# A change to a kernel

A Trainium2 kernel in raw Bass. Each change is traced through the code before it is run; then its result is given, and at the end why.

## The inputs

The reference program's inputs, by name, type and shape:

~~~text
L0_attn_inputs: float32 [8, 2048, 512]
L0_attn_W_rkv: float32 [512, 1536]
L0_attn_b_rkv: float32 [1536]
L0_attn_W_o: float32 [512, 512]
L0_attn_b_o: float32 [512]
L0_attn_nu_log: float32 [512]
L0_attn_gamma_log: float32 [512]
L0_ffn_W_r: float32 [512, 512]
L0_ffn_W_k: float32 [512, 512]
L0_ffn_W_v: float32 [512, 512]
L0_ffn_mu_r: float32 [512]
L0_ffn_mu_k: float32 [512]
~~~

## The kernel

This version passes the check below. Parts that the changes do not touch are left out, as marked.

~~~python
import math
from contextlib import ExitStack
import concourse.bass as bass
from concourse import mybir
F32 = mybir.dt.float32
F32R = mybir.dt.float32r
ALU = mybir.AluOpType
ACT = mybir.ActivationFunctionType
P = 128
H = 512
NC = H // P
TB = 512
NT = TB // P
HALF = TB // 2
HT = NT // 2
NH = 2
EPS_LN = 1e-5
EPS_DEN = 1e-6
class Step:
    def __init__(self, per_batch, s=None, batch=None, j=0, blocks=0):
        self.per_batch, self.batch, self.blocks = per_batch, batch, blocks
        self.s = s if batch is None else j
    def back(self, n):
        return Step(self.per_batch, self.s - n if self.batch is None else None, self.batch, self.s - n, self.blocks)
    def exists(self):
        return self.batch is not None or 0 <= self.s < self.blocks
    def first_of_batch(self):
        return self.s % self.per_batch == 0
    def odd(self):
        return self.s % 2
    def block(self):
        return self.s if self.batch is None else self.batch * self.per_batch + self.s
    def count(self, per_step, n):
        if self.batch is None:
            v = per_step * self.s + n
            return v if v > 0 else None
        return self.batch * (per_step * self.per_batch) + (per_step * self.s + n)
# ... lines 38 to 45 stand in the diff
    return [n for n, (what, _, i) in enumerate(SLOTS) if what == name and i == index][0]
def program(nc, xT, x, w_rkv, w_o, w_r, w_k, w_v, b_rkv, b_o, nu_log, gamma_log, mu_r, mu_k, out, seq):
    tokens = x.shape[0]
    blocks = tokens // TB
    per_batch = seq // TB
    batches = blocks // per_batch
    assert len(SLOTS) % NBANK == 0 and (3 * NC) % NBANK == 0 and per_batch % 2 == 0
    x_rows = x.rearrange("(n p) h -> n p h", p=P)
    out_rows = out.rearrange("(n p) h -> n p h", p=P)
    with ExitStack() as ctx:
        def sb(name, shape, dt=F32):
            return ctx.enter_context(nc.sbuf_tensor(name, shape, dt))
        def sem(name):
            return ctx.enter_context(nc.semaphore(name))
        def split(name, shape):
            hi = sb(name + "_hi", shape, F32R)
            value = sb(name + "_f", shape, F32)
            size = 4 * math.prod(shape[1:])
            lo = nc.alloc_sbuf_tensor_at(name + "_lo", shape, F32R, offset=nc.sbuf_base - size)
            return hi, lo, value
        wrkv_hi, wrkv_lo, wrkv_f = split("wrkv", [P, NC, 3, NC, P])
        wo_hi, wo_lo, wo_f = split("wo", [P, NC, H])
        wr_hi, wr_lo, wr_f = split("wr", [P, NC, H])
        wk_hi, wk_lo, wk_f = split("wk", [P, NC, H])
# ... lines 70 to 85 stand in the diff
        b_sb = sb("b_sb", [P, 3, NC])
        vecs = sb("vecs", [P, 4, NC])
        neg_br = sb("neg_br", [P, NC])
        nu = sb("nu", [P, NC])
        lam = sb("lam", [P, NC])
        ngsum = sb("ngsum", [P, NC])
        gamma = sb("gamma", [P, NC])
        om_mu = sb("om_mu", [P, 2, NC])
# ... lines 94 to 99 left out
        rstd = sb("rstd", [P, 2, NT])
        shift = sb("shift", [P, 2, NT])
        zero = sb("zero", [P, NC, 1])
        bankA = [ctx.enter_context(nc.psum_tensor(f"bankA{i}", [P, TB], F32)) for i in range(NBANK)]
# ... lines 104 to 111 stand in the diff
        w_hi_made, w_lo_made, wv_halved = sem("w_hi_made"), sem("w_lo_made"), sem("wv_halved")
        s_small, s_bo = sem("vectors_loaded"), sem("bo_loaded")
        s_const = sem("constants_made")
        s_actc = sem("act_constants")
        s_dvec = sem("dve_constants")
        s_id = sem("identity_made")
        s_col0 = sem("previous_column")
# ... lines 119 to 125 stand in the diff
        xk_hi_made, xk_lo_made = sem("xk_hi_made"), sem("xk_lo_made")
        xr_hi_made, xr_lo_made = sem("xr_hi_made"), sem("xr_lo_made")
        ka_hi_made, ka_lo_made = sem("ka_hi_made"), sem("ka_lo_made")
        key_exp, gate_exp, gate_plus1 = sem("key_exp"), sem("gate_exp"), sem("gate_plus1")
        kv_made, u2_scanned, u2_saved, den_made = sem("kv_made"), sem("u2_scanned"), sem("u2_saved"), sem("den_made")
        scale_made, rec_made = sem("scale_made"), sem("rec_made")
        u1_scanned, u1_saved, num_made, att_made = sem("u1_scanned"), sem("u1_saved"), sem("num_made"), sem("att_made")
        sum_begun, z_made = sem("sum_begun"), sem("z_made")
        columns_written = sem("columns_written")
        ln_stats = [sem(f"ln{i}_stats") for i in (1, 2)]
        ln_mean = [sem(f"ln{i}_mean") for i in (1, 2)]
        ln_var = [sem(f"ln{i}_var") for i in (1, 2)]
        ln_rstd = [sem(f"ln{i}_rstd") for i in (1, 2)]
        ln_negated = [sem(f"ln{i}_negated") for i in (1, 2)]
        ln_shift = [sem(f"ln{i}_shift") for i in (1, 2)]
        zT_copied, xk_scaled, xr_scaled = sem("zT_copied"), sem("xk_scaled"), sem("xr_scaled")
# ... lines 142 to 149 stand in the diff
            at = s if n >= 0 else s.back(1)
            what, back, i = SLOTS[n % len(SLOTS)]
            wait(eng, taken[what], at.back(back).count(NT, i + 1))
        pieces = [(0, slice(which, which + 1)) for which in range(3)] + [(c, slice(0, 3)) for c in range(1, NC)]
        w_A = [(wrkv_hi[:, c, n], wrkv_lo[:, c, n], wrkv_f[:, c, n], w_rkv[:, c, n]) for c, n in pieces]
# ... lines 155 to 160 stand in the diff
                step(Step(per_batch, s=s, blocks=blocks))
            with eng.Fori(1, batches) as batch:
                for j in range(-1, per_batch - 1):
                    step(Step(per_batch, batch=batch, j=j, blocks=blocks))
# ... lines 165 to 167 left out
        block = ctx.enter_context(nc.Block())
        @block.sync
        def _(sp):
            def load(piece, loaded):
                _, _, value, source = piece
# ... lines 173 to 178 left out
            sp.dma_start(b_sb[:], b_rkv).then_inc(s_small, 16)
            for i, v in enumerate((nu_log, gamma_log, mu_r, mu_k)):
                sp.dma_start(vecs[:, i], v).then_inc(s_small, 16)
            for i in range(3, len(w_A)):
                load(w_A[i], wA_loaded[i])
            sp.dma_start(bo[:], b_o).then_inc(s_bo, 16)
            for i in range(len(w_rest)):
# ... lines 186 to 215 stand in the diff
            for tile in range(NT):
                sp.wait_ge(stored[tile], 16 * blocks)
        @block.gpsimd
        def _(pool):
            pool.memset(zT[:, :, 0:1], 0.0).then_inc(s_col0, 1)
# ... lines 221 to 223 left out
            pool.memset(ident[:], 0.0).then_inc(s_id, 1)
            pool.wait_ge(s_id, 1)
            pool.affine_select(out=ident[:], in_=ident[:], compare_op=ALU.not_equal, fill=1.0,
# ... lines 227 to 233 stand in the diff
                wait(pool, rec_made, s.count(NC, c + 1))
                pool.tensor_tensor(att_f[:, c], att_f[:, c], gate[:, c % 2], ALU.mult).then_inc(att_made, 1)
            def att_low(s, c):
                wait(pool, att_hi_made, s.count(NC, c + 1))
                pool.tensor_tensor(att_lo[:, c], att_f[:, c], att_hi[:, c], ALU.subtract).then_inc(att_lo_made, 1)
            def inverse_std(s, which, half):
                tiles = slice(HT * half, HT * half + HT)
                wait(pool, ln_mean[which], s.count(NT, HT * half + HT))
                pool.tensor_tensor(ve[:, which, tiles], mv[:, which, tiles, 1], eps_ln[:], ALU.add)\
                    .then_inc(ln_var[which], 1)
                pool.tensor_tensor(shift[:, which, tiles], zero[:, 0:HT, 0], mv[:, which, tiles, 0], ALU.subtract)\
                    .then_inc(ln_negated[which], 1)
                wait(pool, ln_var[which], s.count(NH, half + 1))
                pool.tensor_tensor(rstd[:, which, tiles], ve[:, which, tiles], half_pow[:], ALU.pow)\
                    .then_inc(ln_rstd[which], 1)
                wait(pool, ln_negated[which], s.count(NH, half + 1))
# ... lines 250 to 265 stand in the diff
                if s2.exists():
                    residual(s2, 1)
                if s1.exists():
                    inverse_std(s1, 0, 0)
                if s2.exists():
                    inverse_std(s2, 1, 1)
                if s1.exists():
                    inverse_std(s1, 0, 1)
                att(s, 0)
# ... lines 275 to 307 stand in the diff
                residual(s.back(2), 1)
                inverse_std(s.back(2), 1, 1)
            steps(pool, step, last_block, last_half)
        @block.scalar
        def _(act):
            def x_high(s):
                for c in range(NC):
                    wait(act, x_loaded[c], s.count(16, 16))
                    wait(act, r_ready, s.back(1).count(NC, NC))
                    act.activation(x_hi[:, c], x_f[:, c], ACT.Copy).then_inc(x_hi_made, 1)
            def weight_A_high(i):
                hi, _, value, _ = w_A[i]
                act.wait_ge(wA_loaded[i], 16)
                act.activation(hi, value, ACT.Copy).then_inc(wA_hi_made, 1)
            def weight_high(i):
                hi, _, value, _ = w_rest[i]
                act.wait_ge(w_loaded[i], 16)
                if i == W_V:
                    act.activation(value, value, ACT.Copy, scale=GATE_SCALE).then_inc(wv_halved, 1)
                    act.wait_ge(wv_halved, 1)
                act.activation(hi, value, ACT.Copy).then_inc(w_hi_made, 1)
# ... lines 329 to 333 left out
            def exp_gate(s, c):
                wait(act, r_ready, s.count(NC, c + 1))
                wait(act, att_made, s.count(NC, c - 1))
                act.activation(gate[:, c % 2], bankA[(3 * c + 2) % NBANK][:], ACT.Exp, bias=neg_br[:, c:c + 1],
                               scale=-1.0).then_inc(gate_exp, 1)
                wait(act, gate_exp, s.count(NC, c + 1))
                act.activation(gate[:, c % 2], gate[:, c % 2], ACT.Copy, bias=1.0).then_inc(gate_plus1, 1)
# ... lines 341 to 398 stand in the diff
            weight_A_high(2)
            act.wait_ge(s_small, 80)
            act.activation(nu[:], vecs[:, 0], ACT.Exp).then_inc(s_actc, 1)
            act.wait_ge(s_actc, 1)
            act.activation(lam[:], nu[:], ACT.Exp, scale=-1.0).then_inc(s_actc, 1)
            weight_A_high(3)
            act.wait_ge(s_dvec, 1)
            act.activation(gamma[:], ngsum[:], ACT.Exp).then_inc(s_actc, 1)
            weight_A_high(4)
# ... lines 408 to 478 stand in the diff
            def weight_A_low(i):
                hi, lo, value, _ = w_A[i]
                dve.wait_ge(wA_hi_made, i + 1)
                dve.tensor_tensor(lo, value, hi, ALU.subtract).then_inc(wA_lo_made, 1)
            def x_low(s):
                for c in range(NC):
                    wait(dve, x_hi_made, s.count(NC, c + 1))
                    dve.tensor_tensor(x_lo[:, c], x_f[:, c], x_hi[:, c], ALU.subtract).then_inc(x_lo_made, 1)
# ... lines 487 to 536 left out
            def statistics(s, which, half, rows, made):
                for i in range(HT):
                    tile = HT * half + i
                    wait(dve, made, s.count(NT, tile + 1))
                    dve.bn_stats(st[:, which, tile], rows(tile)).then_inc(ln_stats[which], 1)
                wait(dve, ln_stats[which], s.count(NT, HT * half + HT))
                dve.memset(held[:], 0.0)
                for i in range(HT):
                    tile = HT * half + i
# ... lines 546 to 638 stand in the diff
            def project(s, c, which):
                n = 3 * c + which
                m = n - NBANK
# ... lines 642 to 644 left out
                bank = bankA[n % NBANK]
                if s.batch is None and s.s == 0:
                    pe.wait_ge(wA_lo_made, which + 1 if c == 0 else 3 + c)
                for h in range(NC):
# ... lines 649 to 656 left out
                    last = pe.matmul(bank[:], w_lo, x_hi[:, h], start=False, stop=(h == NC - 1))
                last.then_inc((k_ready, v_ready, r_ready)[which], 1)
            def rows_product(s, name, index, a_hi, a_lo, tokens_at, w_hi, w_lo, begun=False):
                bank = psum_of(name, index)
                for c in range(NC):
                    hi, lo = a_hi[:, c, tokens_at:tokens_at + P], a_lo[:, c, tokens_at:tokens_at + P]
                    pe.matmul(bank[:], hi, w_hi[:, c], start=(c == 0 and not begun), stop=False, skip_group_check=begun)
                    pe.matmul(bank[:], hi, w_lo[:, c], start=False, stop=False, skip_group_check=begun)
                    last = pe.matmul(bank[:], lo, w_hi[:, c], start=False, stop=(c == NC - 1), skip_group_check=begun)
                last.then_inc(ready[name], 1)
            def attention_out(s, half, run):
                for tile in range(HT * half, HT * half + HT):
                    wait(pe, sum_begun, s.count(NT, tile + 1))
# ... lines 670 to 763 stand in the diff
    import concourse.bacc as bacc
    from concourse.bass_utils import run_bass_kernel_spmd
    x = np.asarray(inputs["L0_attn_inputs"])
    B, L, Hx = x.shape
    tokens = B * L
    rows = x.reshape(tokens, Hx)
# ... lines 770 to 798 left out
~~~

## The check

Each version is built for the chip and then run in the instruction-level simulator with its race detector on. The run must end, and the outputs must be finite and agree with the reference within bounds. A version can fail by a data race, a semaphore race, a deadlock, NaN or inf, wrong values, a read of memory that it has not written, or a refusal by the build. The simulator fills memory that was never written with NaN and refuses most reads of bytes that still belong to an earlier tile. The race detector takes semaphore waits and drains, with what follows from them, as order. Queue order serves between TensorE's matmuls and transposes, except in the row-tile case below; on another engine it does not order a compute instruction's write after an earlier compute instruction's read, whatever the distance. It also counts as data races, when nothing orders them, two engines on one PSUM bank and 32-partition quadrant, reads included; two matmuls from different row tiles of one tiling mode into one bank and quadrant; and two Pool instructions in which different Q7 cores both read or both write the same 16 partitions, the cores being counted from each operand's start partition. A wait on an engine's compute instruction covers its earlier compute instructions. Most reads of SBUF or PSUM bytes last written under another tensor's name are refused, padding included.

## Change 1, to the kernel above

~~~diff
--- before.py
+++ after.py
@@ -38,8 +38,8 @@
 def wait(eng, sem, value):
     if value is not None:
         eng.wait_ge(sem, value)
-OTHERS = [("V", 2, 2, 2), ("WO", 1, 0, 4), ("T", 1, 0, 2), ("T", 1, 2, 2), ("R", 1, 0, 2),
-          ("K", 1, 0, 2), ("V", 1, 0, 2), ("R", 1, 2, 2), ("K", 1, 2, 2)]
+OTHERS = [("WO", 1, 0, 4), ("T", 1, 0, 4), ("K", 1, 0, 4), ("R", 1, 0, 2), ("V", 1, 0, 2), ("R", 1, 2, 2),
+          ("V", 1, 2, 2)]
 SLOTS = [(name, back, first + i) for name, back, first, n in OTHERS for i in range(n)]
 NBANK = 4
 def slot_of(name, index):
@@ -70,16 +70,17 @@
         wv_hi, wv_lo, wv_f = split("wv", [P, NC, H])
         x_hi, x_lo, x_f = split("x", [P, NC, TB])
         att_hi, att_lo, att_f = split("att", [P, NC, TB])
-        xk_hi, xk_lo, xk_f = split("xk", [P, NC, HALF])
+        xk_hi, xk_lo, xk_f = split("xk", [P, NC, TB])
+        ka_hi, ka_lo, ka_f = xk_hi, xk_lo, xk_f
         xr_hi, xr_lo, xr_f = split("xr", [P, NC, HALF])
-        ka_hi, ka_lo, ka_f = split("ka", [P, NC, HALF])
-        y = sb("y", [P, 6, H])
-        t = sb("t", [P, NT, H])
+        y = sb("y", [P, HT, H])
+        z = sb("z", [P, NT, H])
+        t = sb("t", [P, HT, H])
         gate = sb("gate", [P, 2, TB])
         key = sb("key", [P, 2, TB])
         kv = sb("kv", [P, TB])
         u2 = sb("u2", [P, TB])
-        zT = sb("zT", [P, NC, HALF + 1])
+        zT = sb("zT", [P, NC, TB + 1])
         bo = sb("bo", [P, H])
         ident = sb("ident", [P, P])
         carry = sb("carry", [P, 2, NC])
@@ -104,8 +105,6 @@
         bankB = [ctx.enter_context(nc.psum_tensor(f"bankB{i}", [P, 512], F32)) for i in range(NBANK)]
         def psum_of(name, index):
             return bankB[slot_of(name, index) % NBANK]
-        def y_slot(s, tile):
-            return tile if tile < HT else tile + HT * s.odd()
         wA_loaded = [sem(f"wA_loaded{i}") for i in range(6)]
         wA_hi_made, wA_lo_made = sem("wA_hi_made"), sem("wA_lo_made")
         w_loaded = [sem(f"w_loaded{i}") for i in range(4)]
@@ -119,7 +118,7 @@
         k_ready, v_ready, r_ready = sem("k_ready"), sem("v_ready"), sem("r_ready")
         ready = {n: sem(n + "_ready") for n in ("WO", "T", "R", "K", "V")}
         x_loaded = [sem(f"x_loaded{c}") for c in range(NC)]
-        y_loaded = [sem(f"y_loaded{i}") for i in range(NT)]
+        y_loaded = [sem(f"y_loaded{i}") for i in range(HT)]
         stored = [sem(f"stored{i}") for i in range(NT)]
         x_hi_made, x_lo_made = sem("x_hi_made"), sem("x_lo_made")
         att_hi_made, att_lo_made = sem("att_hi_made"), sem("att_lo_made")
@@ -142,8 +141,6 @@
         xk_made, xr_made = sem("xk_made"), sem("xr_made")
         tanh_made, relu_made, sq_made = sem("tanh_made"), sem("relu_made"), sem("sq_made")
         o_made, y2_made, out_made = sem("o_made"), sem("y2_made"), sem("out_made")
-        def r_and_k(run, for_r, for_k):
-            return (for_r, for_k) if run.exists() else (for_k, for_r)
         taken = {"V": o_made, "WO": z_made, "T": zT_copied, "R": tanh_made, "K": relu_made}
         def bank_free(eng, s, name, index):
             n = slot_of(name, index) - NBANK
@@ -155,6 +152,7 @@
         w_rest = [(wo_hi[:], wo_lo[:], wo_f[:], w_o), (wr_hi[:], wr_lo[:], wr_f[:], w_r),
                   (wk_hi[:], wk_lo[:], wk_f[:], w_k), (wv_hi[:], wv_lo[:], wv_f[:], w_v)]
         W_WO, W_R, W_K, W_V = range(4)
+        W_LOWS = (W_WO, W_K, W_R, W_V)
         GATE_SCALE = 0.5
         def steps(eng, step, last_block, last_half):
             for s in range(per_batch - 1):
@@ -186,30 +184,34 @@
                 load(w_rest[i], w_loaded[i])
             def store(s, half):
                 for i in range(HT):
-                    wait(sp, out_made, s.count(NT, HT * half + i + 1))
-                    sp.dma_start(out_rows[s.block() * NT + (HT * half + i)], t[:, HT * half + i])\
-                        .then_inc(stored[HT * half + i], 16)
-            def load_rows(s, half, user):
+                    tile = HT * half + i
+                    wait(sp, out_made, s.count(NT, tile + 1))
+                    sp.dma_start(out_rows[s.block() * NT + tile], z[:, tile]).then_inc(stored[tile], 16)
+            def load_rows(s, half):
                 for i in range(HT):
                     tile = HT * half + i
-                    wait(sp, y2_made, user.count(NT, tile + 1))
-                    sp.dma_start(y[:, y_slot(s, tile)], x_rows[s.block() * NT + tile]).then_inc(y_loaded[tile], 16)
+                    wait(sp, sum_begun, s.count(NT, tile - 1))
+                    sp.dma_start(y[:, i], x_rows[s.block() * NT + tile]).then_inc(y_loaded[i], 16)
             def load_xT(s):
                 wait(sp, r_ready, s.back(1).count(NC, NC))
                 for c in range(NC):
                     sp.dma_start(x_f[:, c], xT[s.block(), :, c]).then_inc(x_loaded[c], 16)
             def step(s):
-                if s.back(2).exists():
-                    store(s.back(2), 1)
-                load_rows(s, 1, s.back(2))
+                s1, s2 = s.back(1), s.back(2)
+                if s1.exists():
+                    load_rows(s1, 1)
+                if s2.exists():
+                    store(s2, 1)
+                load_rows(s, 0)
                 if s.back(-1).exists():
                     load_xT(s.back(-1))
-                load_rows(s, 0, s.back(1))
-                if s.back(1).exists():
-                    store(s.back(1), 0)
+                if s1.exists():
+                    store(s1, 0)
             def last_block(s):
-                store(s.back(2), 1)
-                store(s.back(1), 0)
+                s1, s2 = s.back(1), s.back(2)
+                load_rows(s1, 1)
+                store(s2, 1)
+                store(s1, 0)
             def last_half(s):
                 store(s.back(2), 1)
             steps(sp, step, last_block, last_half)
@@ -227,7 +229,7 @@
                                base=0, pattern=[[-1, P]], channel_multiplier=1).then_inc(s_id, 1)
             def weight_low(i):
                 hi, lo, value, _ = w_rest[i]
-                pool.wait_ge(w_hi_made, i + 1)
+                pool.wait_ge(w_hi_made, W_LOWS.index(i) + 1)
                 pool.tensor_tensor(lo, value, hi, ALU.subtract).then_inc(w_lo_made, 1)
             def att(s, c):
                 wait(pool, num_made, s.count(NC, c + 1))
@@ -250,16 +252,18 @@
                 wait(pool, ln_rstd[which], s.count(NH, half + 1))
                 pool.tensor_tensor(shift[:, which, tiles], shift[:, which, tiles], rstd[:, which, tiles], ALU.mult)\
                     .then_inc(ln_shift[which], 1)
-            def mixed_low(s, half, run):
-                for lo, f, hi, hi_made, lo_made in r_and_k(run, (xr_lo, xr_f, xr_hi, xr_hi_made, xr_lo_made),
-                                                           (xk_lo, xk_f, xk_hi, xk_hi_made, xk_lo_made)):
-                    wait(pool, hi_made, s.count(NH, half + 1))
-                    pool.tensor_tensor(lo[:], f[:], hi[:], ALU.subtract).then_inc(lo_made, 1)
+            def mixed_keys_low(s):
+                for c in range(NC):
+                    wait(pool, xk_hi_made, s.count(NC, c + 1))
+                    pool.tensor_tensor(xk_lo[:, c], xk_f[:, c], xk_hi[:, c], ALU.subtract).then_inc(xk_lo_made, 1)
+            def mixed_gate_low(s, half):
+                wait(pool, xr_hi_made, s.count(NH, half + 1))
+                pool.tensor_tensor(xr_lo[:], xr_f[:], xr_hi[:], ALU.subtract).then_inc(xr_lo_made, 1)
             def residual(s, half):
                 for i in range(HT):
                     tile = HT * half + i
                     wait(pool, o_made, s.count(NT, tile + 1))
-                    pool.tensor_tensor(t[:, tile], t[:, tile], y[:, y_slot(s, tile)], ALU.add).then_inc(y2_made, 1)
+                    pool.tensor_tensor(z[:, tile], t[:, i], z[:, tile], ALU.add).then_inc(y2_made, 1)
             def step(s):
                 s1, s2 = s.back(1), s.back(2)
                 first = s.batch is None and s.s == 0
@@ -275,33 +279,34 @@
                 att_low(s, 0)
                 if first:
                     weight_low(W_WO)
-                if s1.exists():
-                    mixed_low(s1, 0, s)
                 att(s, 1)
                 att_low(s, 1)
                 if first:
-                    weight_low(W_R)
+                    weight_low(W_K)
+                if s1.exists():
+                    mixed_keys_low(s1)
+                    mixed_gate_low(s1, 0)
                 att(s, 2)
                 att_low(s, 2)
                 if first:
-                    weight_low(W_K)
-                if s1.exists():
-                    mixed_low(s1, 1, s)
-                    residual(s1, 0)
+                    weight_low(W_R)
                 att(s, 3)
                 att_low(s, 3)
                 if first:
                     weight_low(W_V)
                 if s1.exists():
+                    mixed_gate_low(s1, 1)
+                    residual(s1, 0)
                     inverse_std(s1, 1, 0)
             def last_block(s):
                 s1, s2 = s.back(1), s.back(2)
+                residual(s2, 1)
                 inverse_std(s1, 0, 0)
-                residual(s2, 1)
+                inverse_std(s2, 1, 1)
                 inverse_std(s1, 0, 1)
-                inverse_std(s2, 1, 1)
-                mixed_low(s1, 0, s)
-                mixed_low(s1, 1, s)
+                mixed_keys_low(s1)
+                mixed_gate_low(s1, 0)
+                mixed_gate_low(s1, 1)
                 residual(s1, 0)
                 inverse_std(s1, 1, 0)
             def last_half(s):
@@ -341,58 +346,61 @@
             def att_high(s, c):
                 wait(act, att_made, s.count(NC, c + 1))
                 act.activation(att_hi[:, c], att_f[:, c], ACT.Copy).then_inc(att_hi_made, 1)
-            def copy_zT(s, half):
-                wait(act, s_col0, s.count(NH, half + 1))
-                for i in range(2):
-                    wait(act, ready["T"], s.count(NT, 2 * half + i + 1))
-                    src = psum_of("T", 2 * half + i)[:].rearrange("p (c n) -> p c n", c=2)
-                    act.activation(zT[:, 2 * i:2 * i + 2, 1:HALF + 1], src, ACT.Copy).then_inc(zT_copied, 1)
-            def previous_scaled(s, half, run):
-                wait(act, zT_copied, s.count(NT, 2 * half + 2))
-                for f, which, made, through in r_and_k(run, (xr_f, 0, xr_scaled, "R"), (xk_f, 1, xk_scaled, "K")):
-                    wait(act, ready[through], s.count(NT, 2 * half))
-                    for c in range(NC):
-                        act.activation(f[:, c], zT[:, c, 0:HALF], ACT.Copy, scale=om_mu[:, which, c:c + 1])\
-                            .then_inc(made, 1)
-            def normalise(s, which, half, source, rows, done):
-                wait(act, ln_shift[which], s.count(NH, half + 1))
-                for i in range(HT):
-                    tile = HT * half + i
-                    act.activation(rows(tile), source(tile), ACT.Identity, bias=shift[:, which, tile:tile + 1],
-                                   scale=rstd[:, which, tile:tile + 1]).then_inc(done, 1)
-            def result_rows(s):
-                return lambda tile: t[:, tile]
-            def z_rows(s):
-                return lambda tile: y[:, y_slot(s, tile)]
-            def sum_rows(tile):
-                return psum_of("WO", tile)[:]
-            def mixed_high(s, half, run):
-                for hi, f, made, hi_made in r_and_k(run, (xr_hi, xr_f, xr_made, xr_hi_made),
-                                                    (xk_hi, xk_f, xk_made, xk_hi_made)):
-                    wait(act, made, s.count(NH * NC, NC * half + NC))
-                    act.activation(hi[:], f[:], ACT.Copy).then_inc(hi_made, 1)
-                if half == NH - 1 and s.back(-1).first_of_batch():
+            def copy_zT(s):
+                wait(act, s_col0, s.count(1, 1))
+                for c in range(NC):
+                    wait(act, ready["T"], s.count(NT, c + 1))
+                    act.activation(zT[:, c, 1:TB + 1], psum_of("T", c)[:], ACT.Copy).then_inc(zT_copied, 1)
+            def previous_keys(s):
+                wait(act, ready["V"], s.count(NT, 0))
+                for c in range(NC):
+                    wait(act, zT_copied, s.count(NC, c + 1))
+                    act.activation(xk_f[:, c], zT[:, c, 0:TB], ACT.Copy, scale=om_mu[:, 1, c:c + 1])\
+                        .then_inc(xk_scaled, 1)
+            def previous_gate(s, half):
+                wait(act, zT_copied, s.count(NC, NC))
+                wait(act, ready["R"], s.count(NT, HT * half))
+                for c in range(NC):
+                    act.activation(xr_f[:, c], zT[:, c, HALF * half:HALF * half + HALF], ACT.Copy,
+                                   scale=om_mu[:, 0, c:c + 1]).then_inc(xr_scaled, 1)
+            def normalise_sum(s, half):
+                wait(act, ln_shift[0], s.count(NH, half + 1))
+                for tile in range(HT * half, HT * half + HT):
+                    wait(act, stored[tile], s.back(1).count(16, 16))
+                    act.activation(z[:, tile], psum_of("WO", tile)[:], ACT.Identity,
+                                   bias=shift[:, 0, tile:tile + 1], scale=rstd[:, 0, tile:tile + 1]).then_inc(z_made, 1)
+            def normalise_result(s, half):
+                wait(act, ln_shift[1], s.count(NH, half + 1))
+                for tile in range(HT * half, HT * half + HT):
+                    act.activation(z[:, tile], z[:, tile], ACT.Identity, bias=shift[:, 1, tile:tile + 1],
+                                   scale=rstd[:, 1, tile:tile + 1]).then_inc(out_made, 1)
+            def mixed_keys_high(s):
+                for c in range(NC):
+                    wait(act, xk_made, s.count(NC, c + 1))
+                    act.activation(xk_hi[:, c], xk_f[:, c], ACT.Copy).then_inc(xk_hi_made, 1)
+            def mixed_gate_high(s, half):
+                wait(act, xr_made, s.count(NH * NC, NC * half + NC))
+                act.activation(xr_hi[:], xr_f[:], ACT.Copy).then_inc(xr_hi_made, 1)
+            def last_column(s):
+                wait(act, xk_made, s.count(NC, NC))
+                wait(act, xr_made, s.count(NH * NC, NH * NC))
+                if s.back(-1).first_of_batch():
                     act.activation(zT[:, :, 0:1], zero[:], ACT.Copy).then_inc(s_col0, 1)
                 else:
-                    act.activation(zT[:, :, 0:1], zT[:, :, HALF:HALF + 1], ACT.Copy).then_inc(s_col0, 1)
+                    act.activation(zT[:, :, 0:1], zT[:, :, TB:TB + 1], ACT.Copy).then_inc(s_col0, 1)
             def tanh(s, half):
                 for i in range(HT):
                     tile = HT * half + i
                     wait(act, ready["R"], s.count(NT, tile + 1))
-                    wait(act, stored[tile], s.back(1).count(16, 16))
-                    act.activation(t[:, tile], psum_of("R", tile)[:], ACT.Tanh, scale=0.5).then_inc(tanh_made, 1)
-            def key_square(s, half):
-                for i in range(2):
-                    n = 2 * half + i
-                    part = slice(2 * i, 2 * i + 2)
-                    src = psum_of("K", n)[:].rearrange("p (c n) -> p c n", c=2)
-                    wait(act, ready["K"], s.count(NT, n + 1))
-                    wait(act, ready["V"], s.count(NT, 2 * half))
-                    act.activation(ka_f[:, part], src, ACT.Relu).then_inc(relu_made, 1)
-                    wait(act, relu_made, s.count(NT, n + 1))
-                    act.activation(ka_hi[:, part], ka_f[:, part], ACT.Square).then_inc(ka_hi_made, 1)
-                    wait(act, ka_hi_made, s.count(NT, n + 1))
-                    act.activation(ka_f[:, part], ka_f[:, part], ACT.Square).then_inc(sq_made, 1)
+                    wait(act, y2_made, s.count(NT, tile - 1))
+                    act.activation(t[:, i], psum_of("R", tile)[:], ACT.Tanh, scale=0.5).then_inc(tanh_made, 1)
+            def key_square(s, d):
+                wait(act, ready["K"], s.count(NT, NT))
+                act.activation(ka_f[:, d], psum_of("K", d)[:], ACT.Relu).then_inc(relu_made, 1)
+                wait(act, relu_made, s.count(NT, d + 1))
+                act.activation(ka_hi[:, d], ka_f[:, d], ACT.Square).then_inc(ka_hi_made, 1)
+                wait(act, ka_hi_made, s.count(NT, d + 1))
+                act.activation(ka_f[:, d], ka_f[:, d], ACT.Square).then_inc(sq_made, 1)
             weight_A_high(0)
             x_high(Step(per_batch, s=0, blocks=blocks))
             weight_A_high(1)
@@ -408,71 +416,81 @@
             weight_A_high(5)
             act.wait_ge(s_dvec, 3)
             def step(s):
-                s1 = s.back(1)
+                s1, s2 = s.back(1), s.back(2)
                 first = s.batch is None and s.s == 0
                 exp_key(s, 0)
                 exp_gate(s, 0)
                 if first:
                     weight_high(W_WO)
                 if s1.exists():
-                    normalise(s1, 0, 0, sum_rows, z_rows(s1), z_made)
+                    normalise_sum(s1, 0)
+                if s2.exists():
+                    normalise_result(s2, 1)
                 exp_key(s, 1)
-                if s.back(2).exists():
-                    normalise(s.back(2), 1, 1, result_rows(s.back(2)), result_rows(s.back(2)), out_made)
-                if s1.exists():
-                    copy_zT(s1, 0)
-                    normalise(s1, 0, 1, sum_rows, z_rows(s1), z_made)
-                    previous_scaled(s1, 0, s)
+                if s1.exists():
+                    normalise_sum(s1, 1)
+                exp_gate(s, 1)
                 att_high(s, 0)
-                exp_gate(s, 1)
-                if first:
-                    weight_high(W_R)
-                if s1.exists():
-                    mixed_high(s1, 0, s)
+                if first:
+                    weight_high(W_K)
+                if s1.exists():
+                    copy_zT(s1)
+                    previous_keys(s1)
+                    mixed_keys_high(s1)
                 exp_key(s, 2)
                 exp_gate(s, 2)
                 att_high(s, 1)
                 if first:
-                    weight_high(W_K)
-                if s1.exists():
-                    copy_zT(s1, 1)
-                    tanh(s1, 0)
+                    weight_high(W_R)
+                if s1.exists():
+                    previous_gate(s1, 0)
+                    mixed_gate_high(s1, 0)
+                if first:
+                    x_high(s.back(-1))
+                if s1.exists():
                     key_square(s1, 0)
-                    previous_scaled(s1, 1, s)
-                if first:
-                    x_high(s.back(-1))
+                    key_square(s1, 1)
                 att_high(s, 2)
                 exp_key(s, 3)
+                if s1.exists():
+                    key_square(s1, 2)
+                    key_square(s1, 3)
                 exp_gate(s, 3)
                 if first:
                     weight_high(W_V)
                 if s1.exists():
-                    mixed_high(s1, 1, s)
+                    tanh(s1, 0)
+                    previous_gate(s1, 1)
+                    mixed_gate_high(s1, 1)
+                    last_column(s1)
                 if s.back(-1).exists() and not first:
                     x_high(s.back(-1))
                 att_high(s, 3)
                 if s1.exists():
-                    normalise(s1, 1, 0, result_rows(s1), result_rows(s1), out_made)
                     tanh(s1, 1)
-                    key_square(s1, 1)
+                    normalise_result(s1, 0)
             def last_block(s):
                 s1, s2 = s.back(1), s.back(2)
-                normalise(s1, 0, 0, sum_rows, z_rows(s1), z_made)
-                copy_zT(s1, 0)
-                previous_scaled(s1, 0, s)
-                normalise(s1, 0, 1, sum_rows, z_rows(s1), z_made)
-                normalise(s2, 1, 1, result_rows(s2), result_rows(s2), out_made)
-                mixed_high(s1, 0, s)
-                copy_zT(s1, 1)
+                normalise_sum(s1, 0)
+                normalise_result(s2, 1)
+                normalise_sum(s1, 1)
+                copy_zT(s1)
+                previous_keys(s1)
+                mixed_keys_high(s1)
+                previous_gate(s1, 0)
+                mixed_gate_high(s1, 0)
                 key_square(s1, 0)
+                key_square(s1, 1)
+                key_square(s1, 2)
+                key_square(s1, 3)
                 tanh(s1, 0)
-                previous_scaled(s1, 1, s)
-                mixed_high(s1, 1, s)
-                key_square(s1, 1)
+                previous_gate(s1, 1)
+                mixed_gate_high(s1, 1)
+                last_column(s1)
                 tanh(s1, 1)
-                normalise(s1, 1, 0, result_rows(s1), result_rows(s1), out_made)
+                normalise_result(s1, 0)
             def last_half(s):
-                normalise(s.back(2), 1, 1, result_rows(s.back(2)), result_rows(s.back(2)), out_made)
+                normalise_result(s.back(2), 1)
             steps(act, step, last_block, last_half)
         @block.vector
         def _(dve):
@@ -546,93 +564,99 @@
                     dve.bn_aggr(mv[:, which, tile], st[:, which, tile]).then_inc(ln_mean[which], 1)
             def begin_sum(s, half, run):
                 for tile in range(HT * half, HT * half + HT):
-                    wait(dve, y_loaded[tile], s.count(16, 16))
+                    wait(dve, y_loaded[tile % HT], s.count(32, 16 * (tile // HT) + 16))
                     if s.batch is None and s.s == 0 and tile == 0:
                         dve.wait_ge(s_bo, 16)
                     bank_free(dve, run, "WO", tile)
                     if s.batch is None and s.s == 0:
                         dve.wait_ge(columns_written, NBANK)
-                    dve.tensor_tensor(psum_of("WO", tile)[:], y[:, y_slot(s, tile)], bo[:], ALU.add)\
-                        .then_inc(sum_begun, 1)
+                    dve.tensor_tensor(psum_of("WO", tile)[:], y[:, tile % HT], bo[:], ALU.add).then_inc(sum_begun, 1)
             def sum_rows(tile):
                 return psum_of("WO", tile)[:]
-            def mix(s, half, run):
-                for f, which, scaled, made in r_and_k(run, (xr_f, 0, xr_scaled, xr_made),
-                                                      (xk_f, 1, xk_scaled, xk_made)):
-                    for c in range(NC):
-                        wait(dve, scaled, s.count(NH * NC, NC * half + c + 1))
-                        dve.scalar_tensor_tensor(out=f[:, c], in0=zT[:, c, 1:HALF + 1],
-                                                 scalar=vecs[:, 2 + which, c:c + 1], in1=f[:, c],
-                                                 op0=ALU.mult, op1=ALU.add).then_inc(made, 1)
-            def key_low(s, half):
-                for i in range(2):
-                    part = slice(2 * i, 2 * i + 2)
-                    wait(dve, sq_made, s.count(NT, 2 * half + i + 1))
-                    dve.tensor_tensor(ka_lo[:, part], ka_f[:, part], ka_hi[:, part], ALU.subtract)\
-                        .then_inc(ka_lo_made, 1)
+            def mix_keys(s):
+                for c in range(NC):
+                    wait(dve, xk_scaled, s.count(NC, c + 1))
+                    dve.scalar_tensor_tensor(out=xk_f[:, c], in0=zT[:, c, 1:TB + 1], scalar=vecs[:, 3, c:c + 1],
+                                             in1=xk_f[:, c], op0=ALU.mult, op1=ALU.add).then_inc(xk_made, 1)
+            def mix_gate(s, half):
+                for c in range(NC):
+                    wait(dve, xr_scaled, s.count(NH * NC, NC * half + c + 1))
+                    dve.scalar_tensor_tensor(out=xr_f[:, c], in0=zT[:, c, HALF * half + 1:HALF * half + HALF + 1],
+                                             scalar=vecs[:, 2, c:c + 1], in1=xr_f[:, c], op0=ALU.mult, op1=ALU.add)\
+                        .then_inc(xr_made, 1)
+            def key_low(s, d):
+                wait(dve, sq_made, s.count(NT, d + 1))
+                dve.tensor_tensor(ka_lo[:, d], ka_f[:, d], ka_hi[:, d], ALU.subtract).then_inc(ka_lo_made, 1)
             def gated_values(s, half):
                 for i in range(HT):
                     tile = HT * half + i
                     wait(dve, ready["V"], s.count(NT, tile + 1))
                     wait(dve, tanh_made, s.count(NT, tile + 1))
-                    dve.scalar_tensor_tensor(out=t[:, tile], in0=t[:, tile], scalar=1.0, in1=psum_of("V", tile)[:],
+                    dve.scalar_tensor_tensor(out=t[:, i], in0=t[:, i], scalar=1.0, in1=psum_of("V", tile)[:],
                                              op0=ALU.add, op1=ALU.mult).then_inc(o_made, 1)
-            def result_rows(s):
-                return lambda tile: t[:, tile]
+            def result_rows(tile):
+                return z[:, tile]
             def step(s):
                 s1, s2 = s.back(1), s.back(2)
                 first = s.batch is None and s.s == 0
+                if s2.exists():
+                    gated_values(s2, 1)
                 if s1.exists():
                     begin_sum(s1, 0, s)
                 denominator(s, 0)
-                if s2.exists():
-                    gated_values(s2, 1)
                 if s1.exists():
                     begin_sum(s1, 1, s)
                     statistics(s1, 0, 0, sum_rows, ready["WO"])
                 if s2.exists():
-                    statistics(s2, 1, 1, result_rows(s2), y2_made)
+                    statistics(s2, 1, 1, result_rows, y2_made)
                 if s1.exists():
                     statistics(s1, 0, 1, sum_rows, ready["WO"])
                 numerator(s, 0)
-                if s1.exists():
-                    mix(s1, 0, s)
                 denominator(s, 1)
                 numerator(s, 1)
+                if s1.exists():
+                    mix_keys(s1)
                 denominator(s, 2)
                 numerator(s, 2)
                 if s1.exists():
+                    mix_gate(s1, 0)
+                if first:
+                    x_low(s.back(-1))
+                if s1.exists():
                     key_low(s1, 0)
-                    mix(s1, 1, s)
-                if first:
-                    x_low(s.back(-1))
+                    key_low(s1, 1)
                 denominator(s, 3)
                 if s1.exists():
-                    gated_values(s1, 0)
+                    key_low(s1, 2)
+                    key_low(s1, 3)
                 if s.back(-1).exists() and not first:
                     x_low(s.back(-1))
                 numerator(s, 3)
                 if s1.exists():
-                    statistics(s1, 1, 0, result_rows(s1), y2_made)
-                    key_low(s1, 1)
+                    gated_values(s1, 0)
+                    mix_gate(s1, 1)
+                    statistics(s1, 1, 0, result_rows, y2_made)
             def last_block(s):
                 s1, s2 = s.back(1), s.back(2)
+                gated_values(s2, 1)
                 begin_sum(s1, 0, s)
+                begin_sum(s1, 1, s)
                 statistics(s1, 0, 0, sum_rows, ready["WO"])
-                gated_values(s2, 1)
-                begin_sum(s1, 1, s)
+                statistics(s2, 1, 1, result_rows, y2_made)
                 statistics(s1, 0, 1, sum_rows, ready["WO"])
-                statistics(s2, 1, 1, result_rows(s2), y2_made)
-                mix(s1, 0, s)
+                mix_keys(s1)
+                mix_gate(s1, 0)
                 key_low(s1, 0)
-                mix(s1, 1, s)
+                key_low(s1, 1)
+                key_low(s1, 2)
+                key_low(s1, 3)
                 gated_values(s1, 0)
-                statistics(s1, 1, 0, result_rows(s1), y2_made)
-                key_low(s1, 1)
+                mix_gate(s1, 1)
+                statistics(s1, 1, 0, result_rows, y2_made)
             def last_half(s):
                 s2 = s.back(2)
                 gated_values(s2, 1)
-                statistics(s2, 1, 1, result_rows(s2), y2_made)
+                statistics(s2, 1, 1, result_rows, y2_made)
             steps(dve, step, last_block, last_half)
         @block.tensor
         def _(pe):
@@ -670,94 +694,80 @@
                     if tile == 0:
                         wait(pe, att_lo_made, s.count(NC, NC))
                     if s.batch is None and s.s == 0:
-                        pe.wait_ge(w_lo_made, W_WO + 1)
+                        pe.wait_ge(w_lo_made, W_LOWS.index(W_WO) + 1)
                     rows_product(s, "WO", tile, att_hi, att_lo, tile * P, wo_hi, wo_lo, begun=True)
-            def transposes(s, half, run):
-                for i in range(2):
-                    n = 2 * half + i
-                    bank_free(pe, run, "T", n)
-                    wait(pe, z_made, s.count(NT, HT * half + HT))
-                    if s.batch is None and s.s == 0:
-                        pe.wait_ge(s_id, 2)
-                    for c in range(2):
-                        for tile in range(HT):
-                            at = c * HALF + tile * P
-                            chunk = 2 * i + c
-                            rows = y[:, y_slot(s, HT * half + tile), chunk * P:(chunk + 1) * P]
-                            last = pe.transpose(psum_of("T", n)[:, at:at + P], rows, ident[:])
+            def transposes(s, run):
+                wait(pe, z_made, s.count(NT, NT))
+                if s.batch is None and s.s == 0:
+                    pe.wait_ge(s_id, 2)
+                for c in range(NC):
+                    bank_free(pe, run, "T", c)
+                    for tile in range(NT):
+                        last = pe.transpose(psum_of("T", c)[:, tile * P:(tile + 1) * P],
+                                            z[:, tile, c * P:(c + 1) * P], ident[:])
                     last.then_inc(ready["T"], 1)
             def receptance(s, half, run):
                 for i in range(HT):
                     bank_free(pe, run, "R", HT * half + i)
                     wait(pe, xr_lo_made, s.count(NH, half + 1))
                     if s.batch is None and s.s == 0:
-                        pe.wait_ge(w_lo_made, W_R + 1)
+                        pe.wait_ge(w_lo_made, W_LOWS.index(W_R) + 1)
                     rows_product(s, "R", HT * half + i, xr_hi, xr_lo, i * P, wr_hi, wr_lo)
-            def keys(s, half, run):
-                for i in range(2):
-                    n = 2 * half + i
-                    bank_free(pe, run, "K", n)
-                    wait(pe, xk_lo_made, s.count(NH, half + 1))
-                    if s.batch is None and s.s == 0:
-                        pe.wait_ge(w_lo_made, W_K + 1)
-                    for d in range(2):
-                        dst = psum_of("K", n)[:, d * HALF:(d + 1) * HALF]
-                        cols = slice((2 * i + d) * P, (2 * i + d + 1) * P)
-                        for c in range(NC):
-                            pe.matmul(dst, wk_hi[:, c, cols], xk_hi[:, c], start=(c == 0 and d == 0), stop=False,
-                                      skip_group_check=True)
-                            pe.matmul(dst, wk_hi[:, c, cols], xk_lo[:, c], start=False, stop=False,
-                                      skip_group_check=True)
-                            last = pe.matmul(dst, wk_lo[:, c, cols], xk_hi[:, c], start=False, stop=(c == NC - 1),
-                                             skip_group_check=True)
+            def keys(s, run):
+                if s.batch is None and s.s == 0:
+                    pe.wait_ge(w_lo_made, W_LOWS.index(W_K) + 1)
+                for d in range(NC):
+                    bank_free(pe, run, "K", d)
+                    bank, cols = psum_of("K", d), slice(d * P, (d + 1) * P)
+                    for c in range(NC):
+                        if d == 0:
+                            wait(pe, xk_lo_made, s.count(NC, c + 1))
+                        pe.matmul(bank[:], wk_hi[:, c, cols], xk_hi[:, c], start=(c == 0), stop=False)
+                        pe.matmul(bank[:], wk_hi[:, c, cols], xk_lo[:, c], start=False, stop=False)
+                        last = pe.matmul(bank[:], wk_lo[:, c, cols], xk_hi[:, c], start=False, stop=(c == NC - 1))
                     last.then_inc(ready["K"], 1)
             def values(s, half, run):
                 for i in range(HT):
-                    bank_free(pe, run, "V", HT * half + i)
-                    wait(pe, ka_lo_made, s.count(NT, 2 * half + 2))
+                    tile = HT * half + i
+                    bank_free(pe, run, "V", tile)
+                    wait(pe, ka_lo_made, s.count(NT, NT))
                     if s.batch is None and s.s == 0:
-                        pe.wait_ge(w_lo_made, W_V + 1)
-                    rows_product(s, "V", HT * half + i, ka_hi, ka_lo, i * P, wv_hi, wv_lo)
+                        pe.wait_ge(w_lo_made, W_LOWS.index(W_V) + 1)
+                    rows_product(s, "V", tile, ka_hi, ka_lo, tile * P, wv_hi, wv_lo)
             def step(s):
-                s1, s2 = s.back(1), s.back(2)
+                s1 = s.back(1)
                 for which in range(3):
                     project(s, 0, which)
-                if s2.exists():
-                    values(s2, 1, s)
                 if s1.exists():
                     attention_out(s1, 0, s)
                     attention_out(s1, 1, s)
-                project(s, 1, 0)
-                if s1.exists():
-                    transposes(s1, 0, s)
-                project(s, 1, 1)
-                project(s, 1, 2)
+                for which in range(3):
+                    project(s, 1, which)
+                if s1.exists():
+                    transposes(s1, s)
                 for which in range(3):
                     project(s, 2, which)
                 if s1.exists():
-                    transposes(s1, 1, s)
-                    receptance(s1, 0, s)
-                    keys(s1, 0, s)
+                    keys(s1, s)
                 for which in range(3):
                     project(s, 3, which)
                 if s1.exists():
+                    receptance(s1, 0, s)
                     values(s1, 0, s)
                     receptance(s1, 1, s)
-                    keys(s1, 1, s)
+                    values(s1, 1, s)
             def last_block(s):
-                s1, s2 = s.back(1), s.back(2)
+                s1 = s.back(1)
                 attention_out(s1, 0, s)
-                values(s2, 1, s)
-                transposes(s1, 0, s)
                 attention_out(s1, 1, s)
-                transposes(s1, 1, s)
-                keys(s1, 0, s)
+                transposes(s1, s)
+                keys(s1, s)
                 receptance(s1, 0, s)
                 values(s1, 0, s)
-                keys(s1, 1, s)
                 receptance(s1, 1, s)
+                values(s1, 1, s)
             def last_half(s):
-                values(s.back(2), 1, s)
+                pass
             steps(pe, step, last_block, last_half)
 def kernel(**inputs):
     import numpy as np
~~~

### Trace

1. Hunks in order.
 - `OTHERS` is reordered: WO, T and K become full four-slot groups, then R0-1, V0-1, R2-3, V2-3 (20 slots, banks bankB0-3).
 - Buffers: `xk` grows to TB and `ka_*` becomes the same objects. `y` and `t` are HT tiles, `z` is new with NT tiles, and `zT` has TB+1 columns.
 - `y_slot` and `r_and_k` are removed, `y_loaded` has HT semaphores, and `W_LOWS` gives the weight order.
 - SP: `load_rows` waits on `sum_begun`, `store` reads `z`, and the step order is new.
 - Pool: `mixed_keys_low`, `mixed_gate_low` and `residual` into `z` are new.
 - ACT: `copy_zT`, `previous_*`, `normalise_*`, `mixed_*_high`, `last_column`, `tanh` and `key_square` are new or changed, and the step is reordered.
 - DVE: `begin_sum`, `mix_keys`, `mix_gate`, `key_low` and `gated_values` change, and the step is reordered.
 - PE: `transposes`, `keys`, `values` and the step order change.

2. Space in bytes per partition. Before: xk 8192, ka 8192, y 12288, t 8192, zT 4112, sum 40976. After: xk 16384, y 4096, z 8192, t 4096, zT 8208, sum 40976. The total is unchanged.

3. Banks. Slots: WO0-3 = 0-3, T0-3 = 4-7, K0-3 = 8-11, R0-1 = 12-13, V0-1 = 14-15, R2-3 = 16-17, V2-3 = 18-19; 20 % 4 = 0.
 - `bank_free` for WO0 looks at slot -4, which is slot 16 (R2) one block earlier, so `tanh_made` 3. WO2 looks at V2, so `o_made` 3.
 - T c waits for `z_made` c+1, K d for `zT_copied` d+1, R0 for `relu_made` 1, V0 for `relu_made` 3, R2 for `tanh_made` 1, V2 for `o_made` 1.
 - Each of these semaphores rises four times a block in tile order. After block 0, `begin_sum` seeds a bank whose last TensorE user, R or V, wrote all 512 columns, so the written bits are set and `start=False` adds; for block 0 it waits for `columns_written`. The Trainium skill's PSUM page says an engine write leaves those bits alone. Banks close.

4. `y` reuse. Could a load overwrite rows not yet summed? Tile 2 of block s goes to y[0] after `sum_begun` 4s+1. Tile 0 of block s waits for 4s-1, which is tile 2 of block s-1. `y_loaded[0]` is waited at 32s+16 and 32s+32, and one load at a time is in flight on it. Closed by `wait(sp, sum_begun, s.count(NT, tile - 1))`.

5. `z` reuse. `normalise_sum` waits for `stored[tile]` of the previous block. `residual` overwrites z after `o_made`, which follows `ready["V"]`, a PE increment later than the transposes. `bn_stats` reads z after `y2_made`, and `normalise_result` comes after `ln_shift[1]`. Closed.

6. `t` with two slots: `tanh` tile 0 waits for `y2_made` 4s-1, tile 2 for 4s+1; each is the residual that read the same slot. Closed.

7. `xk`/`ka` sharing. `previous_keys` waits for `ready["V"]` at 4s, so `values` of the previous block has finished. `key_square` waits for `ready["K"]` at 4s+4, so `keys` no longer reads. Names: `xk_f` is rewritten by Relu before Square reads it, and `xk_lo` is written by `key_low` before `values`. Closed.

8. `zT` and `s_col0`. The memset gives 1 and `last_column` adds one a block; `copy_zT` waits for s+1. `last_column` waits for all of `xk_made` and `xr_made`, so both readers are done. Memory order closes; what that wait, and the one before it, do to the queue is followed in step 11.

9. Weights: ACT makes highs in order WO, K, R, V, Pool makes lows in that order, and PE waits for `W_LOWS.index(...) + 1`: 1, 2, 3, 4. They agree.

10. Queue progress, middle step s, first part. PE: project 0, attention_out, project 1, transposes, project 2, keys.
 - ACT's `normalise_sum(s1, 1)` stands before `exp_gate(s, 1)`, and its inputs come from attention_out, already queued.
 - `mixed_keys_high` needs DVE's `mix_keys`, after `numerator(s, 1)`, which has `exp_key(s, 1)` and `exp_gate(s, 1)` ahead of it on ACT.
 - Pool's `mixed_gate_low(s1, 0)` needs `mix_gate(s1, 0)`, queued on DVE after `numerator(s, 2)`. ACT has issued `exp_key(s, 2)` and `exp_gate(s, 2)` by then. The bodies of `numerator` and `denominator` are left out, but nothing printed ties them to `att(s, 2)`. This part advances.

11. Queue progress, second part, non-first step. ACT after `exp_gate(s, 3)`: `tanh(s1, 0)`, `previous_gate(s1, 1)`, `mixed_gate_high(s1, 1)`, `last_column(s1)`, then `x_high(s.back(-1))`, then `att_high(s, 3)`.
 DVE after `denominator(s, 3)`: `key_low(s1, 2)`, `key_low(s1, 3)`, `x_low(s.back(-1))`, `numerator(s, 3)`, `gated_values(s1, 0)`, `mix_gate(s1, 1)`.
 Can ACT reach `x_high` before DVE passes `x_low`? Take s=1, s1=0, next block 2.
 - ACT in `mixed_gate_high(0, 1)`: `wait(act, xr_made, s.count(NH * NC, NC * half + NC))` needs 8. `mix_gate(s1, 0)` supplied 4; the other 4 come only from `mix_gate(s1, 1)`.
 - DVE stands before that in `x_low(2)`: `wait(dve, x_hi_made, s.count(NC, c + 1))` needs 9 for c=0.
 - `x_hi_made` is raised only in `x_high`. Blocks 0 and 1 give 8, and the ninth is `x_high(2)`, behind `mixed_gate_high(0, 1)` on ACT.
 ACT waits for DVE's later instruction and DVE waits for ACT's later instruction. Queues are in order, so neither moves.

12. Does the guard ever avoid it? In step 0, `first` is true: x_high and x_low use the earlier position and s1 does not exist, so step 0 passes. The next step with a successor block has `not first`. With `per_batch` 2 the static loop holds only s=0; the looped step with j=-1 runs block 1 with `batch` set, `exists()` is true, and the counts fit the same cycle. Only an input of two blocks would escape, and the batch loop over `range 1..batches` points to more. The old DVE order had `mix(s1, 1, s)` before x_low, so this cycle is new.

13. Remaining places. In `last_block` there is no x_high or x_low; `mixed_gate_high(s1, 1)` meets `mix_gate(s1, 1)` after `gated_values(s1, 0)`, which needs `tanh(s1, 0)` (ahead on ACT) and V0-1 from PE. That order advances. SP's `load_xT` waits only for `r_ready` and does not break the cycle.

14. Weighing: memory, banks, counts and space close. The crossed order of `mix_gate(s1, 1)` behind `x_low` on DVE, and `x_high` behind `mixed_gate_high(s1, 1)` on ACT, stops both queues on every schedule at the second block. The forecast is a deadlock.

Verdict before the run: it deadlocks (chance of passing: 3 in 100).

### Result

The version deadlocked.

~~~text
DeadlockException: Deadlock detected!
simulate(): machine quiescent with 10 timeline(s) still parked — deadlock:
  Core 0: ACT waits for DVE, DVE waits for ACT.
  The program has branches, so an instruction said to be still to come may never run.
  Core 0: ACT is stuck at I-1353 (Activation, kernel.py:383): xr_made (Sem182) is 4 and must be >= 8. DVE I-2758 (TensorScalarPtr, kernel.py:584) would add 1, but comes 12 instructions after I-2736, where DVE is stuck; 59 more instructions would add to it.
  Core 0: DVE is stuck at I-2736 (TensorTensor, kernel.py:504): x_hi_made (Sem140) is 8 and must be >= 9. ACT I-1359 (Activation, kernel.py:322) would add 1, but comes 4 instructions after I-1353, where ACT is stuck; 23 more instructions would add to it.
  Core 0: PE is stuck at I-4690 (EventSemaphore, just before kernel.py:687): xr_lo_made (Sem147) is 1 and must be >= 2. PL I-577 (TensorTensor, kernel.py:261) would add 1, but comes 3 instructions after I-572, where PL is stuck; 14 more instructions would add to it.
  Core 0: PL is stuck at I-572 (EventSemaphore, just before kernel.py:237): num_made (Sem161) is 7 and must be >= 8. DVE I-2750 (TensorScalarPtr, kernel.py:553) would add 1, but com
~~~

## Trying a fix

Step 11 found this fault. ACT's xr_made is 4 of 8 in mixed_gate_high(s1, 1); DVE's x_hi_made is 8 of 9 in x_low. The PE and PL waits, the latter cut short, follow from DVE's. Moving x_high ahead of tanh(s1, 0) uncrosses them.

~~~diff
--- before.py
+++ after.py
@@ -459,4 +459,6 @@
                 if first:
                     weight_high(W_V)
+                if s.back(-1).exists() and not first:
+                    x_high(s.back(-1))
                 if s1.exists():
                     tanh(s1, 0)
@@ -464,6 +466,4 @@
                     mixed_gate_high(s1, 1)
                     last_column(s1)
-                if s.back(-1).exists() and not first:
-                    x_high(s.back(-1))
                 att_high(s, 3)
                 if s1.exists():
~~~

x_high needs only x_loaded and r_ready of the running block; exp_gate(s, 3) has already waited for the latter, and load_xT stands behind earlier sums and stores. DVE then passes x_low and reaches mix_gate(s1, 1). Counts, buffers and space stay the same. Steps with s2 present were not reached, so a hidden race or wait remains the main risk; their printed orders advance. A pass is likely. Chance of passing: 84 in 100.

The patched version passed the check.

The pass confirms that moving `x_high` ahead of `tanh(s1, 0)` cures the deadlock; the patched version was not run on a chip. One ACT call moved, no wait was added, and nothing of the change is given up. Issuing `mix_gate(s1, 1)` ahead of `x_low` on DVE is another place the printed order offers, but no run tested it.

## Why change 1 failed

The deciding rule comes from the Trainium skill's PSUM page: ScalarE and VectorE queues are strict FIFO, so an instruction behind an unmet wait cannot supply what the other queue lacks. Before the change, DVE issued `mix(s1, 1, s)` ahead of `x_low`, so ACT could pass `mixed_high(s1, 1, s)` and reach `x_high`. A chip would hang too, since the waits themselves are unsatisfiable.

The trace in hindsight. The trace's forecast of a deadlock was right. Step 11 decided it, and step 12 placed it in the first step that is not `first` and has a successor block.

Step 1 has a false item: "WO, T and K become full four-slot groups". `("WO", 1, 0, 4)` already stood in the old `OTHERS`; only T and K were merged from pairs. Nothing later rests on it.

Step 10 rested on the left-out bodies of `numerator` and `denominator`. The failing run already showed that this part advances in the second block. It stopped too early to test those memory closures of steps 3 to 8 that reach into later blocks; the patched version ran to the end with the race detector on, and the check found nothing against them.

To carry over. When per-engine step lists are reordered, check each pair of engines that feed each other in both directions, and each longer ring of engines in which every one waits for the next. Here the producer of `x_hi_made` must stand before ACT's wait on `xr_made`, or DVE's `mix_gate` before its `x_low`.
